# Rebalancing of degree sums and high/low chunk splits between ScalarE and VectorE in the row sweep, with the sweep's tail folded into the first column turn

A Trainium2 kernel in raw Bass, reviewed for correctness before it was run.

## The reference

~~~python
import numpy as np
import jax
import jax.numpy as jnp
def _softmax(x, axis=-1):
    return jax.nn.softmax(x, axis=axis)
def _gelu(x):
    return jax.nn.gelu(x, approximate=True)
def _silu(x):
    return jax.nn.silu(x)
def _sigmoid(x):
    return jax.nn.sigmoid(x)
def _layernorm(x, axis=-1, eps=1e-05):
    m = jnp.mean(x, axis=axis, keepdims=True)
    v = jnp.var(x, axis=axis, keepdims=True)
    return (x - m) / jnp.sqrt(v + eps)
def _scatter_add(tgt, idx, src, axis=0):
    return tgt.at[idx].add(src)
def _segment_sum(src, seg, n):
    return jax.ops.segment_sum(src, seg, n)
kernel_name = 'mk_adj_resnorm_d1_adj_r2_5ab0a3'
def setup_inputs(seed: int=0):
    np.random.seed(seed)
    _w = jnp.asarray
    def _rec_inputs():
        import jax
        import jax.numpy as jnp
        _gk = jax.random.key(seed)
        x = -0.0002928 + 1 * jax.random.normal(jax.random.fold_in(_gk, 1), (8192, 256), jnp.float32)
        _a = jax.random.bernoulli(jax.random.fold_in(_gk, 2), 0.00195312, (8192, 8192))
        _a = jnp.logical_or(_a, jnp.swapaxes(_a, -1, -2))
        _a = jnp.logical_or(_a, jnp.eye(8192, dtype=bool))
        _af = _a.astype(jnp.float32)
        _af = _af * jax.random.uniform(jax.random.fold_in(_gk, 3), (8192, 8192), jnp.float32, 0.05, 1)
        adj = _af
        return (x, adj)
    x, adj = _rec_inputs()
    def _L0_gnn_setup():
        import jax, jax.numpy as jnp
        import numpy as np
        EPS = 1e-08
        key = jax.random.key(seed)
        k1, k2, k3, k4 = jax.random.split(key, 4)
        N, IN, OUT = (4096, 256, 256)
        x = jax.random.normal(k1, (N, IN), dtype=jnp.float32)
        adj = jax.random.uniform(k2, (N, N), dtype=jnp.float32)
        W = jax.random.normal(k3, (OUT, IN), dtype=jnp.float32) * (1.0 / np.sqrt(IN))
        b = jax.random.normal(k4, (OUT,), dtype=jnp.float32) * 0.01
        return {'x': x, 'adj': adj, 'W': W, 'b': b}
    _L0_gnn_all = _L0_gnn_setup()
    _L0_gnn_in = {k: v for k, v in _L0_gnn_all.items() if k in ('W', 'b')}
    del _L0_gnn_all
    return {'x': x, 'adj': adj, 'L0_gnn_W': _L0_gnn_in['W'], 'L0_gnn_b': _L0_gnn_in['b']}
def reference(x, adj, L0_gnn_W, L0_gnn_b):
    import jax
    import jax.numpy as jnp
    def _L0_gnn_ref(x, adj, W, b):
        import jax, jax.numpy as jnp
        import numpy as np
        EPS = 1e-08
        deg = adj.sum(axis=1)
        dis = (deg + EPS) ** (-0.5)
        a_norm = dis[:, None] * adj * dis[None, :]
        h = a_norm @ x
        return h @ W.T + b
    x = _layernorm(x + _L0_gnn_ref(x, adj, L0_gnn_W, L0_gnn_b), axis=-1)
    return x
_drawn_inputs = setup_inputs
def setup_inputs(seed=0):
    import zlib
    import numpy as np
    out = dict(_drawn_inputs(seed))
    spreads = {}
    factors = {'L0_gnn_b': 6.272}
    for name, (base, spread) in spreads.items():
        noise = np.random.default_rng([zlib.crc32(name.encode()), seed]).standard_normal(out[name].shape)
        drawn = base * np.exp(spread * noise) if base else spread * noise
        out[name] = jnp.asarray(drawn.astype(out[name].dtype))
    for name, factor in factors.items():
        out[name] = (out[name] * factor).astype(out[name].dtype)
    return out
~~~

## The kernel before

This version passed the check below.

~~~python
import concourse.bass as bass
from concourse import mybir
from concourse.alu_op_type import AluOpType as ALU
from contextlib import ExitStack
F32 = mybir.dt.float32
F32R = mybir.dt.float32r
ACT = mybir.ActivationFunctionType
AX_X = mybir.AxisListType.X
P = 128
N = 8192
D = 256
Q = 32
PANELS = N // P
TILES = 8
CHUNKS = PANELS // TILES
GROUPS = CHUNKS
CW = TILES * P
QUARTERS = 4
QW = N // QUARTERS
QT = QW // P
ROWGROUPS = P // Q
RING = 3
DEG_EPS = 1e-8
NORM_EPS = 1e-5
FIRST_CHUNKS = TILES * sum(range(GROUPS))
FIRST_PANELS = PANELS - TILES
TURN = CHUNKS + 1
FOLD_AFTER = 0
SPREAD_AFTER, SAVE_AFTER, DEGREES_AFTER, Y_AFTER = 0, 1, 3, 5
def rows_base(g):
    return TILES * sum(range(g))
def cols_base(g):
    return FIRST_CHUNKS + TILES * TURN * g
def ring_slot(t, period):
    return 1 if period > 1 and period % RING == 1 and t == period - 1 else t % RING
def ring_distances():
    periods = [("rows", g, g) for g in range(1, GROUPS)] + [("cols", g, TURN) for g in range(GROUPS // 2)]
    used, n, found = {}, 0, {}
    for sweep, g, period in periods:
        least = [RING] * period
        for _ in range(TILES):
            for t in range(period):
                slot = ring_slot(t, period)
                least[t] = min(least[t], n - used.get(slot, -RING))
                used[slot] = n
                n += 1
        found[sweep, g] = least
    return found
def gnn_kernel(nc, adj_rows, adj_cols, x, x_t, w_t, bias, out, partial):
    x_panels = x.rearrange("(n p) d -> n p d", p=P)
    out_panels = out.rearrange("(n p) d -> n p d", p=P)
    ctx = ExitStack()
    with ctx:
        def sb(name, shape, dt=F32):
            return ctx.enter_context(nc.sbuf_tensor(name, shape, dt))
        def sem(name):
            return ctx.enter_context(nc.semaphore(name))
        raw = sb("raw", [P, QUARTERS, QW])
        tr = sb("tr", [P, 2, CW])
        hi = sb("hi", [P, RING, CW], F32R)
        lo = sb("lo", [P, RING, CW], F32R)
        y = sb("y", [P, PANELS, 2 * D], F32R)
        wt_sb = sb("wt_sb", [P, 2, D])
        xt_sb = sb("xt_sb", [P, 2, P])
        bias_sb = sb("bias_sb", [P, D])
        same_row = sb("same_row", [P, Q])
        minus_half = sb("minus_half", [P, 1])
        ones = sb("ones", [P, 1])
        sums = sb("sums", [P, 2, QUARTERS, ROWGROUPS])
        row_sum = sb("row_sum", [P, ROWGROUPS])
        spread = sb("spread", [P, ROWGROUPS, Q])
        deg_col = sb("deg_col", [P, 1])
        dis = sb("dis", [P, PANELS])
        spill = sb("spill", [P, D])
        raw_more = sb("raw_more", [P, CW])
        res = tr[:, 0, :].rearrange("p (i j d) -> p i j d", i=2, j=2)
        part = tr[:, 1, :].rearrange("p (i j d) -> p i j d", i=2, j=2)
        z = sb("z", [P, 2, D])
        stats = sb("stats", [P, 6])
        mean_var = sb("mean_var", [P, 2])
        var_eps = sb("var_eps", [P, 1])
        rstd = sb("rstd", [P, 1])
        prod = ctx.enter_context(nc.psum_tensor("prod", [P, 2, 2 * D], F32))
        y_ps = ctx.enter_context(nc.psum_tensor("y_ps", [P, 2 * D], F32))
        deg_ps = ctx.enter_context(nc.psum_tensor("deg_ps", [P, 2 * D], F32))
        unused = ctx.enter_context(nc.psum_tensor("unused", [P, ROWGROUPS, QW // ROWGROUPS], F32))
        rows_in = [sem(f"rows_in{k}") for k in range(QUARTERS)]
        cols_in = [sem(f"cols_in{k}") for k in range(TURN)]
        const_in = sem("const_in")
        xt_in = sem("xt_in")
        res_in = sem("res_in")
        consts_made = sem("consts_made")
        summed = [sem(f"summed{k}") for k in range(QUARTERS)]
        transposed = sem("transposed")
        hi_done = sem("hi_done")
        lo_done = sem("lo_done")
        chunk_used = sem("chunk_used")
        row_sum_done = sem("row_sum_done")
        spread_done = sem("spread_done")
        fold_done = sem("fold_done")
        deg_done = sem("deg_done")
        dis_done = sem("dis_done")
        y_ps_done = sem("y_ps_done")
        y_hi_done = sem("y_hi_done")
        y_done = sem("y_done")
        half_read = sem("half_read")
        prod_read = sem("prod_read")
        spill_out = sem("spill_out")
        res_done = sem("res_done")
        z_done = sem("z_done")
        stats_done = sem("stats_done")
        mean_var_done = sem("mean_var_done")
        var_done = sem("var_done")
        rstd_done = sem("rstd_done")
        out_done = sem("out_done")
        out_stored = [sem(f"out_stored{j}") for j in range(2)]
        block = ctx.enter_context(nc.Block())
        def wait_apart(eng, semaphore, count):
            eng.compute_val(count)
            eng.wait_ge(consts_made, 3 + ROWGROUPS)
            eng.wait_ge(semaphore, count)
        def raw_chunk(slot):
            return raw[:, slot // 2, slot % 2 * CW:(slot % 2 + 1) * CW] if slot < CHUNKS else raw_more[:, :]
        distances = ring_distances()
        def turn_chunk(g, t):
            return (0, g + t) if t < CHUNKS - g else (1, t - 1)
        def turn_panels(g, i):
            return g * TILES + i, (GROUPS - 1 - g) * TILES + i
        def res_loads(g, i):
            return (3 * TILES if g > 0 else 0) + max(g - 1, 0) * 4 * TILES + (4 if g > 0 else 3) * (i + 1)
        @block.sync
        def _(sp):
            def load_quarter(p, k):
                sp.dma_start(raw[:, k, :], adj_rows[p, k, :, :]).then_inc(rows_in[k], 16)
            def wait_quarter_used(g, p, q, k):
                wait_apart(sp, summed[k], p + 1)
                if g > 2 * k:
                    wait_apart(sp, transposed, rows_base(g) + q * g + min(g, 2 * k + 2))
            for k in range(QUARTERS):
                load_quarter(0, k)
            for g in range(GROUPS):
                last = g == GROUPS - 1
                with sp.Fori(0, TILES - 1 if last else TILES) as q:
                    p = g * TILES + q
                    for k in range(QUARTERS):
                        wait_quarter_used(g, p, q, k)
                        load_quarter(p + 1, k)
            def load_chunk(g, i, t):
                j, c = turn_chunk(g, t)
                sp.dma_start(raw_chunk(t), adj_cols[turn_panels(g, i)[j], c, :, :]).then_inc(cols_in[t], 16)
            def load_res(g, i):
                turn = g * TILES + i
                if not isinstance(turn, int) or turn > 0:
                    wait_apart(sp, res_in, 16 * res_loads(g, i - 1))
                if not isinstance(turn, int) or turn > 1:
                    wait_apart(sp, z_done, 2 * turn - 2)
                for j, p in enumerate(turn_panels(g, i)):
                    sp.dma_start(res[:, i % 2, j, :], x_panels[p, :, :]).then_inc(res_in, 16)
                    if g > 0 or j > 0:
                        sp.dma_start(part[:, i % 2, j, :], partial[p, :, :]).then_inc(res_in, 16)
            load_chunk(0, 0, TURN - 1)
            for t in range(CHUNKS):
                if t % 2 == 0:
                    wait_quarter_used(GROUPS - 1, PANELS - 1, TILES - 1, t // 2)
                load_chunk(0, 0, t)
            sp.wait_ge(lo_done, FIRST_CHUNKS)
            sp.wait_ge(spill_out, 16 * FIRST_PANELS)
            load_res(0, 0)
            def load_turn(g, i):
                for t in range(TURN):
                    wait_apart(sp, lo_done, cols_base(g) + (i - 1) * TURN + t + 1)
                    load_chunk(g, i, t)
                    if t == 2:
                        load_res(g, i)
            load_turn(0, 1)
            for g in range(GROUPS // 2):
                with sp.Fori(2 if g == 0 else 0, TILES) as i:
                    load_turn(g, i)
        @block.gpsimd
        def _(pool):
            pool.dma_start(wt_sb[:, :, :], w_t).then_inc(const_in, 16)
            pool.dma_start(bias_sb[:, :], bias).then_inc(const_in, 16)
            pool.dma_start(xt_sb[:, :, :], x_t[0, :, :, :]).then_inc(xt_in, 16)
            pool.memset(minus_half[:, :], -0.5).then_inc(consts_made, 1)
            pool.memset(ones[:, :], 1.0).then_inc(consts_made, 1)
            pool.memset(same_row[:, :], 0.0).then_inc(consts_made, 1)
            for a in range(ROWGROUPS):
                pool.wait_ge(consts_made, 3 + a)
                pool.affine_select(out=same_row[:, :], in_=same_row[:, :], compare_op=ALU.not_equal, fill=1.0,
                                   base=-Q * a, pattern=[[-1, Q]], channel_multiplier=1).then_inc(consts_made, 1)
            def powers(p):
                wait_apart(pool, deg_done, p + 1)
                pool.tensor_tensor(dis[:, bass.ds(p, 1)], deg_col[:, :], minus_half[:, :], ALU.pow)\
                    .then_inc(dis_done, 1)
            def store_partial(p):
                pool.wait_ge(prod_read, p - TILES + 1)
                pool.dma_start(partial[p, :, :], spill[:, :]).then_inc(spill_out, 16)
            def load_xt(p):
                pool.wait_ge(y_ps_done, p)
                pool.dma_start(xt_sb[:, :, :], x_t[p, :, :, :]).then_inc(xt_in, 16)
            with pool.Fori(1, TILES + 1) as p:
                powers(p - 1)
                load_xt(p)
            with pool.Fori(TILES + 1, PANELS) as p:
                powers(p - 1)
                load_xt(p)
                store_partial(p - 1)
            powers(PANELS - 1)
            store_partial(PANELS - 1)
            def add_bias(g, i):
                wait_apart(pool, res_in, 16 * res_loads(g, i))
                for j in range(2):
                    pool.tensor_tensor(res[:, i % 2, j, :], res[:, i % 2, j, :], bias_sb[:, :], ALU.add)\
                        .then_inc(res_done, 1)
            def finish(g, i):
                for j, p in enumerate(turn_panels(g, i)):
                    done = 2 * (g * TILES + i) + j + 1
                    pool.wait_ge(var_done, done)
                    pool.tensor_tensor(rstd[:, :], var_eps[:, :], minus_half[:, :], ALU.pow).then_inc(rstd_done, 1)
                    pool.wait_ge(out_done, done)
                    pool.dma_start(out_panels[p, :, :], z[:, j, :]).then_inc(out_stored[j], 16)
            for g in range(GROUPS // 2):
                with pool.Fori(0, TILES) as i:
                    add_bias(g, i)
                    finish(g, i)
            for j in range(2):
                pool.wait_ge(out_stored[j], 16 * PANELS // 2)
        @block.scalar
        def _(act):
            def sum_quarter(p, k):
                act.wait_ge(rows_in[k], 16 * (p + 1))
                if k > 0:
                    act.wait_ge(summed[k - 1], p + 1)
                elif not isinstance(p, int) or p > 0:
                    act.wait_ge(summed[QUARTERS - 1], p)
                for r in range(ROWGROUPS):
                    ins = act.activation(unused[:, r, :], raw[:, k, r * QW // ROWGROUPS:(r + 1) * QW // ROWGROUPS],
                                         ACT.Copy, accum_out=sums[:, p % 2, k, r:r + 1])
                ins.then_inc(summed[k], 1)
            def high_part(src, n, slot, distance):
                used = n - distance + 1
                if not isinstance(used, int) or used > 0:
                    act.wait_ge(chunk_used, used)
                act.activation(hi[:, slot, :], src, ACT.Copy).then_inc(hi_done, 1)
            def y_high(p):
                act.wait_ge(dis_done, p + 1)
                act.wait_ge(y_ps_done, p + 1)
                act.activation(y[:, p, 0:D], y_ps[:, 0:D], ACT.Copy, scale=dis[:, bass.ds(p, 1)])\
                    .then_inc(y_hi_done, 1)
            def rows_panel(g, q):
                p, n0 = g * TILES + q, rows_base(g) + q * g
                if not isinstance(p, int) or p > 1:
                    act.wait_ge(row_sum_done, p - 1)
                for k in range(QUARTERS):
                    sum_quarter(p, k)
                    for c in range(2 * k, min(g, 2 * k + 2)):
                        act.wait_ge(transposed, n0 + c + 1)
                        high_part(tr[:, c % 2, :], n0 + c, ring_slot(c, g), distances["rows", g][c])
                    if k == 2 and (not isinstance(p, int) or p > 0):
                        y_high(p - 1)
            for g in range(GROUPS):
                peeled = {0: 2, 1: 1}.get(g, 0)
                for q in range(peeled):
                    rows_panel(g, q)
                with act.Fori(peeled, TILES) as q:
                    rows_panel(g, q)
            y_high(PANELS - 1)
            for g in range(GROUPS // 2):
                with act.Fori(0, TILES) as i:
                    for t in range(TURN):
                        act.wait_ge(cols_in[t], 16 * (g * TILES + i + 1))
                        high_part(raw_chunk(t), cols_base(g) + i * TURN + t, ring_slot(t, TURN),
                                  distances["cols", g][t])
        @block.vector
        def _(dve):
            dve.wait_ge(consts_made, 3 + ROWGROUPS)
            def transpose(g, n0, c):
                split = n0 + c - 1 if c >= 2 else n0
                if not isinstance(split, int) or split > 0:
                    dve.wait_ge(lo_done, split)
                k, h = c // 2, c % 2 * TILES
                blocks = raw[:, k, :].rearrange("p (r t c) -> p t r c", r=ROWGROUPS, c=Q)[:, h:h + TILES]
                dve.transpose(tr[:, c % 2, :].rearrange("p (t r c) -> p t r c", t=TILES, c=Q), blocks)\
                    .then_inc(transposed, 1)
            def low_part(src, n, slot):
                dve.wait_ge(hi_done, n + 1)
                dve.tensor_tensor(lo[:, slot, :], src, hi[:, slot, :].bitcast(F32), ALU.subtract)\
                    .then_inc(lo_done, 1)
            def spread_sums(p):
                for k in range(QUARTERS):
                    dve.wait_ge(summed[k], p + 1)
                dve.tensor_reduce(row_sum[:, :], sums[:, p % 2, :, :].rearrange("p k r -> p r k"), AX_X, ALU.add)\
                    .then_inc(row_sum_done, 1)
                dve.wait_ge(row_sum_done, p + 1)
                if not isinstance(p, int) or p > 0:
                    dve.wait_ge(fold_done, p)
                dve.tensor_tensor(spread[:, :, :], same_row[:, None, :].to_broadcast([P, ROWGROUPS, Q]),
                                  row_sum[:, :, None].to_broadcast([P, ROWGROUPS, Q]), ALU.mult)\
                    .then_inc(spread_done, 1)
            def degrees(p):
                dve.wait_ge(fold_done, p + 1)
                if not isinstance(p, int) or p > 0:
                    dve.wait_ge(dis_done, p)
                dve.tensor_scalar(deg_col[:, :], deg_ps[:, 0:1], DEG_EPS, None, ALU.add).then_inc(deg_done, 1)
            def y_low(p):
                dve.wait_ge(y_hi_done, p + 1)
                dve.scalar_tensor_tensor(out=y[:, p, D:2 * D], in0=y_ps[:, 0:D], scalar=dis[:, bass.ds(p, 1)],
                                         in1=y[:, p, 0:D].bitcast(F32), op0=ALU.mult, op1=ALU.subtract)\
                    .then_inc(y_done, 1)
            def save_partial(p, chunks):
                m = p - TILES
                dve.wait_ge(chunk_used, chunks)
                if not isinstance(m, int) or m > 0:
                    dve.wait_ge(spill_out, 16 * m)
                dve.tensor_copy(spill[:, :], prod[:, p % 2, D:2 * D]).then_inc(half_read, 1)
                dve.wait_ge(half_read, m + 1)
                dve.tensor_tensor(spill[:, :], prod[:, p % 2, 0:D], spill[:, :], ALU.add).then_inc(prod_read, 1)
            def rows_panel(g, q, with_last, with_partial):
                p, n0 = g * TILES + q, rows_base(g) + q * g
                def next_transpose(c):
                    if c % 2 == 0:
                        dve.wait_ge(rows_in[c // 2], 16 * (p + 1))
                    transpose(g, n0, c)
                if g > 0:
                    next_transpose(0)
                for c in range(max(g, 1)):
                    last = c >= g - 1
                    if c + 1 < g:
                        next_transpose(c + 1)
                    if g > 0:
                        low_part(tr[:, c % 2, :], n0 + c, ring_slot(c, g))
                    if with_last and c == SPREAD_AFTER:
                        spread_sums(p - 1)
                    if with_partial and (c == SAVE_AFTER or last and c < SAVE_AFTER):
                        save_partial(p - 1, n0)
                    if with_last and (c == DEGREES_AFTER or last and c < DEGREES_AFTER):
                        degrees(p - 1)
                    if with_last and (c == Y_AFTER or last and c < Y_AFTER):
                        y_low(p - 1)
            for g in range(GROUPS):
                peeled = 2 if g <= 1 else 0
                for q in range(peeled):
                    rows_panel(g, q, with_last=g + q > 0, with_partial=g * q > 0)
                with dve.Fori(peeled, TILES) as q:
                    rows_panel(g, q, with_last=True, with_partial=g > 0)
            spread_sums(PANELS - 1)
            degrees(PANELS - 1)
            y_low(PANELS - 1)
            save_partial(PANELS - 1, FIRST_CHUNKS)
            def add_up(g, i, j):
                p, seq = turn_panels(g, i)[j], 2 * (g * TILES + i) + j
                m = FIRST_PANELS + seq
                chunks = cols_base(g) + i * TURN + (CHUNKS - g if j == 0 else TURN)
                ours = part[:, i % 2, j, :]
                dve.wait_ge(chunk_used, chunks)
                dve.wait_ge(res_done, seq + 1)
                if g > 0 or not isinstance(i, int) or i > 0:
                    dve.wait_ge(out_stored[j], 16 * (g * TILES + i))
                if g > 0 or j > 0:
                    dve.tensor_tensor(ours, prod[:, j, D:2 * D], ours, ALU.add).then_inc(half_read, 1)
                else:
                    dve.tensor_copy(ours, prod[:, j, D:2 * D]).then_inc(half_read, 1)
                dve.wait_ge(half_read, m + 1)
                dve.tensor_tensor(ours, prod[:, j, 0:D], ours, ALU.add).then_inc(prod_read, 1)
                dve.wait_ge(prod_read, m + 1)
                dve.scalar_tensor_tensor(out=z[:, j, :], in0=ours, scalar=dis[:, bass.ds(p, 1)],
                                         in1=res[:, i % 2, j, :], op0=ALU.mult, op1=ALU.add).then_inc(z_done, 1)
                wait_apart(dve, z_done, seq + 1)
                dve.bn_stats(stats[:, :], z[:, j, :]).then_inc(stats_done, 1)
                wait_apart(dve, stats_done, seq + 1)
                dve.bn_aggr(mean_var[:, :], stats[:, :]).then_inc(mean_var_done, 1)
                dve.wait_ge(mean_var_done, seq + 1)
                dve.tensor_scalar(var_eps[:, :], mean_var[:, 1:2], NORM_EPS, None, ALU.add).then_inc(var_done, 1)
            def normalise(g, i, j):
                dve.wait_ge(rstd_done, 2 * (g * TILES + i) + j + 1)
                dve.tensor_scalar(z[:, j, :], z[:, j, :], mean_var[:, 0:1], rstd[:, :], ALU.subtract, ALU.mult)\
                    .then_inc(out_done, 1)
            def cols_turn(g, i, with_last):
                for t in range(TURN):
                    low_part(raw_chunk(t), cols_base(g) + i * TURN + t, ring_slot(t, TURN))
                    for j in range(2):
                        end = CHUNKS - g if j == 0 else TURN
                        for place, step in ((end + 1, add_up), (end + 2, normalise)):
                            if place == t:
                                step(g, i, j)
                            elif place - TURN == t and with_last:
                                step(g, i - 1, j)
            for g in range(GROUPS // 2):
                cols_turn(g, 0, False)
                if g == 0:
                    cols_turn(0, 1, True)
                with dve.Fori(2 if g == 0 else 1, TILES) as i:
                    cols_turn(g, i, True)
                for j in range(2):
                    end = CHUNKS - g if j == 0 else TURN
                    for place, step in ((end + 1, add_up), (end + 2, normalise)):
                        if place >= TURN:
                            step(g, TILES - 1, j)
        @block.tensor
        def _(pe):
            def fold_sums(p):
                pe.wait_ge(spread_done, p + 1)
                if not isinstance(p, int) or p > 0:
                    pe.wait_ge(deg_done, p)
                pe.matmul(deg_ps[:, 0:1], spread[:, :, :].rearrange("p r c -> p (r c)"), ones[:, :],
                          start=True, stop=True).then_inc(fold_done, 1)
            def x_w(p):
                pe.wait_ge(xt_in, 16 * (p + 1))
                if not isinstance(p, int) or p > 0:
                    pe.wait_ge(y_done, p)
                for h in range(2):
                    ins = pe.matmul(y_ps[:, 0:D], xt_sb[:, h, :], wt_sb[:, h, :], start=h == 0, stop=h == 1)
                ins.then_inc(y_ps_done, 1)
            def multiply(bank, n, slot, c, first, last):
                pe.wait_ge(lo_done, n + 1)
                for t in range(TILES):
                    tile = c * TILES + t
                    cols = slice(t * P, (t + 1) * P)
                    def by_high(stop):
                        return pe.matmul(prod[:, bank, :], hi[:, slot, cols], y[:, tile, :],
                                         start=first and t == 0, stop=stop)
                    def by_low():
                        return pe.matmul(prod[:, bank, D:2 * D], lo[:, slot, cols], y[:, tile, 0:D],
                                         start=False, stop=False)
                    if t < TILES - 1:
                        by_high(False)
                        by_low()
                    else:
                        by_low()
                        by_high(last).then_inc(chunk_used, 1)
            def rows_panel(g, q, with_last):
                p, n0 = g * TILES + q, rows_base(g) + q * g
                m = p - TILES
                if with_last and g <= 1:
                    fold_sums(p - 1)
                    x_w(p - 1)
                if g > 0 and (not isinstance(m, int) or m > 1):
                    pe.wait_ge(prod_read, m - 1)
                for c in range(g):
                    if c == g - 1:
                        pe.wait_ge(y_done, TILES * g)
                    multiply(p % 2, n0 + c, ring_slot(c, g), c, c == 0, c == g - 1)
                    if g > 1 and c == FOLD_AFTER:
                        fold_sums(p - 1)
                        x_w(p - 1)
            pe.wait_ge(const_in, 32)
            for g in range(GROUPS):
                peeled = 2 if g <= 1 else 0
                for q in range(peeled):
                    rows_panel(g, q, with_last=g + q > 0)
                with pe.Fori(peeled, TILES) as q:
                    rows_panel(g, q, with_last=True)
            fold_sums(PANELS - 1)
            x_w(PANELS - 1)
            for g in range(GROUPS // 2):
                with pe.Fori(0, TILES) as i:
                    for t in range(TURN):
                        j, c = turn_chunk(g, t)
                        if t in (0, CHUNKS - g):
                            pe.wait_ge(prod_read, FIRST_PANELS + 2 * (g * TILES + i) + j - 1)
                        if c == CHUNKS - 1:
                            pe.wait_ge(y_done, PANELS)
                        multiply(j, cols_base(g) + i * TURN + t, ring_slot(t, TURN), c,
                                 t in (0, CHUNKS - g), c == CHUNKS - 1)
def kernel(x, adj, L0_gnn_W, L0_gnn_b):
    import numpy as _np
    import concourse.bacc as _bacc
    from concourse import mybir as _mybir
    from concourse.bass_utils import run_bass_kernel_spmd as _run
    x, adj, w, b = (_np.asarray(a) for a in (x, adj, L0_gnn_W, L0_gnn_b))
    arrays = {
        "adj_rows": _np.ascontiguousarray(
            adj.reshape(PANELS, ROWGROUPS, Q, QUARTERS, QT, ROWGROUPS, Q).transpose(0, 3, 5, 2, 1, 4, 6)
        ).reshape(PANELS, QUARTERS, P, QW),
        "adj_cols": _np.ascontiguousarray(
            adj.reshape(PANELS, P, CHUNKS, TILES, P).transpose(0, 2, 4, 3, 1)
        ).reshape(PANELS, CHUNKS, P, CW),
        "x": _np.ascontiguousarray(x),
        "x_t": _np.ascontiguousarray(x.reshape(PANELS, P, 2, P).transpose(0, 3, 2, 1)),
        "w_t": _np.ascontiguousarray(w.reshape(D, 2, P).transpose(2, 1, 0)),
        "bias": _np.ascontiguousarray(_np.broadcast_to(b, (P, D))),
    }
    nc = _bacc.Bacc("TRN2", target_bir_lowering=False, num_devices=1)
    f32 = _mybir.dt.float32
    ins = {k: nc.dram_tensor(k, a.shape, f32, kind="ExternalInput").ap() for k, a in arrays.items()}
    out = nc.dram_tensor("out", (N, D), f32, kind="ExternalOutput").ap()
    partial = nc.dram_tensor("partial", (PANELS, P, D), f32).ap()
    gnn_kernel(nc, out=out, partial=partial, **ins)
    r = _run(nc, [arrays], core_ids=[0])
    return r.results[0]["out"]
~~~

## The change

In the early row groups ScalarE carries most of the work, so VectorE now takes quarters 0 and 2 of the degree sums for groups 0 to 2 and quarter 0 for group 3, chosen by `dve_sums`. ScalarE's high-part splits are spread evenly between its four quarter sums by `split_by`, instead of two chunks per quarter. The last panel's degree, partial save and y computation move inside the first column turn. The closing steps of each column group run inside the next group's first turn, so the engines do not drain at these boundaries.

~~~diff
--- before.py
+++ after.py
@@ -26,8 +26,12 @@
 FIRST_PANELS = PANELS - TILES
 TURN = CHUNKS + 1
 FOLD_AFTER = 0
 SPREAD_AFTER, SAVE_AFTER, DEGREES_AFTER, Y_AFTER = 0, 1, 3, 5
+def dve_sums(g):
+    return (0, 2) if g <= 2 else (0,) if g == 3 else ()
+def split_by(g, k):
+    return -(-(k + 1) * g // QUARTERS)
 def rows_base(g):
     return TILES * sum(range(g))
 def cols_base(g):
     return FIRST_CHUNKS + TILES * TURN * g
@@ -226,12 +230,13 @@
             for j in range(2):
                 pool.wait_ge(out_stored[j], 16 * PANELS // 2)
         @block.scalar
         def _(act):
-            def sum_quarter(p, k):
+            def sum_quarter(g, p, k):
                 act.wait_ge(rows_in[k], 16 * (p + 1))
-                if k > 0:
-                    act.wait_ge(summed[k - 1], p + 1)
+                before = [j for j in range(k) if j not in dve_sums(g)]
+                if before:
+                    act.wait_ge(summed[before[-1]], p + 1)
                 elif not isinstance(p, int) or p > 0:
                     act.wait_ge(summed[QUARTERS - 1], p)
                 for r in range(ROWGROUPS):
                     ins = act.activation(unused[:, r, :], raw[:, k, r * QW // ROWGROUPS:(r + 1) * QW // ROWGROUPS],
@@ -251,10 +256,11 @@
                 p, n0 = g * TILES + q, rows_base(g) + q * g
                 if not isinstance(p, int) or p > 1:
                     act.wait_ge(row_sum_done, p - 1)
                 for k in range(QUARTERS):
-                    sum_quarter(p, k)
-                    for c in range(2 * k, min(g, 2 * k + 2)):
+                    if k not in dve_sums(g):
+                        sum_quarter(g, p, k)
+                    for c in range(split_by(g, k - 1), split_by(g, k)):
                         act.wait_ge(transposed, n0 + c + 1)
                         high_part(tr[:, c % 2, :], n0 + c, ring_slot(c, g), distances["rows", g][c])
                     if k == 2 and (not isinstance(p, int) or p > 0):
                         y_high(p - 1)
@@ -263,15 +269,19 @@
                 for q in range(peeled):
                     rows_panel(g, q)
                 with act.Fori(peeled, TILES) as q:
                     rows_panel(g, q)
-            y_high(PANELS - 1)
+            def cols_turn(g, i):
+                for t in range(TURN):
+                    act.wait_ge(cols_in[t], 16 * (g * TILES + i + 1))
+                    high_part(raw_chunk(t), cols_base(g) + i * TURN + t, ring_slot(t, TURN),
+                              distances["cols", g][t])
+                    if (g, t) == (0, 1) and isinstance(i, int):
+                        y_high(PANELS - 1)
+            cols_turn(0, 0)
             for g in range(GROUPS // 2):
-                with act.Fori(0, TILES) as i:
-                    for t in range(TURN):
-                        act.wait_ge(cols_in[t], 16 * (g * TILES + i + 1))
-                        high_part(raw_chunk(t), cols_base(g) + i * TURN + t, ring_slot(t, TURN),
-                                  distances["cols", g][t])
+                with act.Fori(1 if g == 0 else 0, TILES) as i:
+                    cols_turn(g, i)
         @block.vector
         def _(dve):
             dve.wait_ge(consts_made, 3 + ROWGROUPS)
             def transpose(g, n0, c):
@@ -285,8 +295,12 @@
             def low_part(src, n, slot):
                 dve.wait_ge(hi_done, n + 1)
                 dve.tensor_tensor(lo[:, slot, :], src, hi[:, slot, :].bitcast(F32), ALU.subtract)\
                     .then_inc(lo_done, 1)
+            def sum_quarter(p, k):
+                dve.wait_ge(rows_in[k], 16 * (p + 1))
+                dve.tensor_reduce(sums[:, p % 2, k, :], raw[:, k, :].rearrange("p (r c) -> p r c", r=ROWGROUPS),
+                                  AX_X, ALU.add).then_inc(summed[k], 1)
             def spread_sums(p):
                 for k in range(QUARTERS):
                     dve.wait_ge(summed[k], p + 1)
                 dve.tensor_reduce(row_sum[:, :], sums[:, p % 2, :, :].rearrange("p k r -> p r k"), AX_X, ALU.add)\
@@ -330,24 +344,25 @@
                     if g > 0:
                         low_part(tr[:, c % 2, :], n0 + c, ring_slot(c, g))
                     if with_last and c == SPREAD_AFTER:
                         spread_sums(p - 1)
+                    if c == 0 and dve_sums(g):
+                        sum_quarter(p, 0)
                     if with_partial and (c == SAVE_AFTER or last and c < SAVE_AFTER):
                         save_partial(p - 1, n0)
                     if with_last and (c == DEGREES_AFTER or last and c < DEGREES_AFTER):
                         degrees(p - 1)
                     if with_last and (c == Y_AFTER or last and c < Y_AFTER):
                         y_low(p - 1)
+                    if last and 2 in dve_sums(g):
+                        sum_quarter(p, 2)
             for g in range(GROUPS):
                 peeled = 2 if g <= 1 else 0
                 for q in range(peeled):
                     rows_panel(g, q, with_last=g + q > 0, with_partial=g * q > 0)
                 with dve.Fori(peeled, TILES) as q:
                     rows_panel(g, q, with_last=True, with_partial=g > 0)
             spread_sums(PANELS - 1)
-            degrees(PANELS - 1)
-            y_low(PANELS - 1)
-            save_partial(PANELS - 1, FIRST_CHUNKS)
             def add_up(g, i, j):
                 p, seq = turn_panels(g, i)[j], 2 * (g * TILES + i) + j
                 m = FIRST_PANELS + seq
                 chunks = cols_base(g) + i * TURN + (CHUNKS - g if j == 0 else TURN)
@@ -374,29 +389,35 @@
             def normalise(g, i, j):
                 dve.wait_ge(rstd_done, 2 * (g * TILES + i) + j + 1)
                 dve.tensor_scalar(z[:, j, :], z[:, j, :], mean_var[:, 0:1], rstd[:, :], ALU.subtract, ALU.mult)\
                     .then_inc(out_done, 1)
-            def cols_turn(g, i, with_last):
+            def finish(g, i, t, before):
+                for (of_g, of_i), place in ((before, t + TURN), ((g, i), t)):
+                    for j in range(2):
+                        end = CHUNKS - of_g if j == 0 else TURN
+                        if of_i is not None and place == end + 1:
+                            add_up(of_g, of_i, j)
+                        if of_i is not None and place == end + 2:
+                            normalise(of_g, of_i, j)
+            def cols_turn(g, i, before):
                 for t in range(TURN):
                     low_part(raw_chunk(t), cols_base(g) + i * TURN + t, ring_slot(t, TURN))
-                    for j in range(2):
-                        end = CHUNKS - g if j == 0 else TURN
-                        for place, step in ((end + 1, add_up), (end + 2, normalise)):
-                            if place == t:
-                                step(g, i, j)
-                            elif place - TURN == t and with_last:
-                                step(g, i - 1, j)
+                    finish(g, i, t, before)
+                    if before[1] is None:
+                        if t == 0:
+                            degrees(PANELS - 1)
+                        if t == 1:
+                            save_partial(PANELS - 1, FIRST_CHUNKS)
+                        if t == 3:
+                            y_low(PANELS - 1)
             for g in range(GROUPS // 2):
-                cols_turn(g, 0, False)
+                cols_turn(g, 0, (g - 1, TILES - 1) if g > 0 else (0, None))
                 if g == 0:
-                    cols_turn(0, 1, True)
+                    cols_turn(0, 1, (0, 0))
                 with dve.Fori(2 if g == 0 else 1, TILES) as i:
-                    cols_turn(g, i, True)
-                for j in range(2):
-                    end = CHUNKS - g if j == 0 else TURN
-                    for place, step in ((end + 1, add_up), (end + 2, normalise)):
-                        if place >= TURN:
-                            step(g, TILES - 1, j)
+                    cols_turn(g, i, (g, i - 1))
+            for j, step in ((1, add_up), (1, normalise)):
+                step(GROUPS // 2 - 1, TILES - 1, j)
         @block.tensor
         def _(pe):
             def fold_sums(p):
                 pe.wait_ge(spread_done, p + 1)
~~~

## The check

The check is the build for the chip, then a run in the instruction-level simulator with its race detector on. The run must end, and the outputs must be finite and agree with the reference within bounds. The ways it can end:

A. it passes
B. a data race: two accesses to the same memory (SBUF, PSUM or DRAM) that nothing orders, a PSUM bank conflict among them
C. a semaphore race: a wait that different increments can meet, or an increment or clear that is not ordered with a wait and can change what the wait sees
D. deadlock or hang: instructions wait on each other for ever, whether the build finds the cycle, the simulator stops, or the run times out
E. NaN or inf turns up in an output or on the way
F. wrong values: finite, but they differ from the reference by more than the check allows
G. a read of memory that was never written or still holds another tile's data, or an access out of bounds
H. the build refuses the kernel: no space, an operand or instruction that the hardware rules do not allow, or a check of the builder such as low-precision accumulation
I. the chip stops the program with an error

## The review, before the run

**Sums shared by two engines.** `sums[:, p % 2, k, :]` is now written by ScalarE or VectorE.
- The reader, `spread_sums`, waits on all four `summed[k]`.
- Reuse two panels later is covered. ScalarE waits `row_sum_done >= p - 1`; VectorE has passed its own `row_sum_done` wait in `spread_sums`.
- The `(r c)` view gives the same four 512-column runs that ScalarE sums.

**`summed[k]` counts.** There is one increment per panel and quarter.
- Quarter 0 changes incrementer at p=32, quarter 2 at p=24. ScalarE first waits for `rows_in[k]` of that panel, and its load was issued after SP saw the VectorE increment. The increments are ordered.

**`unused` PSUM banks.** `before` picks the last quarter ScalarE itself summed, else `summed[3] >= p`. Quarter 3 always belongs to ScalarE, so each bank's rewrite is ordered.

**`raw` reuse.** SP still waits `summed[k]` and `transposed` before reloading. VectorE's quarter-2 sum at the end of panel p only delays the loads of p+1. No cycle there.

**Column tail.**
- In turn (0,0), `degrees(63)` follows low part 0 and `y_high(63)` follows high part 1. `y_low(63)` follows low part 3, ahead of the `y_done >= 64` wait at c=7. This order is acyclic.
- `save_partial(63)` supplies `prod_read` 56, first needed by TensorE at t=8.
- Across groups, `before=(g-1, 7)` gives, at g=1, add_up j=0 at t=0, normalise j=0 then add_up j=1 at t=1, and normalise j=1 at t=2; at g=2 and g=3 the j=0 steps come one and two places earlier, and the j=1 steps at the same t. The final pair is done after the loop. Each step occurs once.

**New place of the high parts.** This deserves the least trust. ScalarE runs `y_high(p - 1)` after the chunks of k=2, so any chunk assigned to k=3 now waits behind it. `y_high(p - 1)` waits `dis_done >= p`, which Pool's `powers(p - 1)` produces after `deg_done >= p`. VectorE produces that in `degrees(p - 1)`, placed after `low_part` of chunk min(3, g-1). So every chunk up to min(3, g-1) must be split at k ≤ 2.

`split_by(g, k)` is ceil((k+1)g/4). Chunk to k:
- g=1: 0→0. g=2: 0→0, 1→2. g=3: 0→0, 1→1, 2→2. All safe.
- g=4: 0→0, 1→1, 2→2, **3→3**.
- g=5: 3→2, 4→3. g=6: 3 and 4→2, 5→3. g=7: 2 and 3→1, 6→3. Safe, since `degrees` needs only chunk 3.

Work out g=4, q=0: p=32 and n0 = `rows_base(4)` = 48.
1. ScalarE splits chunks 0, 1 and 2, so `hi_done` = 51. It then enters `y_high(31)` and waits `dis_done >= 32`.
2. Pool's `powers(31)` waits `deg_done >= 32`.
3. VectorE finishes low parts 0, 1 and 2. At c=3 it first calls `low_part` with n=51, which runs `dve.wait_ge(hi_done, n + 1)`, that is 52. `degrees(31)` comes after it in the same iteration (`c == DEGREES_AFTER`).
4. `hi_done` 52 is the chunk-3 split, which ScalarE reaches only after `y_high(31)` and `sum_quarter` of quarter 3.

ScalarE waits for Pool, Pool for VectorE, VectorE for ScalarE. `degrees(31)` occurs nowhere else, no other instruction increments `dis_done` or `hi_done`, and each engine's queue runs in order. The old code split chunk 3 at k=1, ahead of `y_high`, so it had no such cycle.

**Before panel 32.** In groups 0 to 3 ScalarE never waits directly on a VectorE quarter sum, and `degrees` is always reachable. No race or unwritten read found there. The new `tensor_reduce` is fp32 to fp32 with matching shapes, so the build has no evident reason to refuse it.

Chances: A 3%, B 2%, C 2%, D 90%, E 0.5%, F 1%, G 0.5%, H 1%, I 0%.

Forecast: D

## The result

The version deadlocked.

~~~text
DeadlockException: Deadlock detected!
simulate(): machine quiescent with 6 timeline(s) still parked — deadlock:
  core 0 I-2014: parked on SemWait { wait: SyncWait { sync_type: semaphore, id: 129, ant_name: Some("dis_done"), wait_mode: sem_ge_reg, wait_value: None, wait_reg: Some("Activation_tmp_1899") }, receive_overhead_ns: 4 }
  core 0 I-3419: parked on SemWait { wait: SyncWait { sync_type: semaphore, id: 122, ant_name: Some("hi_done"), wait_mode: sem_ge_reg, wait_value: None, wait_reg: Some("DVE_tmp_3416") }, receive_overhead_ns: 7 }
  core 0 I-3421: parked on DeviceAcquire { device: Engine { engine: DVE, component: WAIT_STAGE }, role: OTHER, parts: DeviceParts { mask: 65535, mode: 0 } }
  core 0 I-5068: parked on SemWait { wait: SyncWait { sync_type: semaphore, id: 132, ant_name: Some("y_done"), wait_mode: sem_ge_imm, wait_value: Some(32), wait_reg: None }, receive_overhead_ns: 12 }
  core 0 I-6366: parked on SemWait { wait: SyncWait { sync_type: semaphore, id: 120, ant_name: Some("summed3"), wait_mode: sem_ge_reg, wait_value: None, wait_reg: Some("SP_tmp_229") }, receive_overhead_ns: 0 }
  core 0 I-6450: parked on SemWait { wait: SyncWait { sync_type: semaphore, id: 128, ant_name: Some("deg_done"), wait_mode: sem_ge_reg, wait_value: None, wait_reg: Some("Pool_Pool___fori_1131_i_snap_1134") }, receive_overhead_ns: 8 }
  Core 0: ACT waits for PL, PL waits for DVE, DVE waits for ACT.
  The program has branches, so an instruction said to be still to come may never run.
  Core 0: ACT is stuck at I-2014 (EventSemaphore, just before kernel.py:253): dis_done (Sem129) is 31 and must be >= 32. PL I-1138 (TensorTensor, kernel.py:197) adds 1 on each pass of its loop, and PL is stuck in that loop at I-6450; 1 more instruction would add to it.
  Core 0: PL is stuck at I-6450 (FusedRegOps, just before kernel.py:197): deg_done (Sem128) is 31 and must be >= 32. DVE I-3422 (TensorScalarPtr, kernel.py:318) would add 1, but comes 2 instructions after I-3419, where DVE is stuck; 4 more instructions would add to it.
  Core 0: DVE is stuck at I-3419 (TensorTensor, kernel.py:297): hi_done (Sem122) is 51 and must be >= 52. ACT I-1940 (Activation, kernel.py:249) adds 1 on each pass of its loop, and ACT is stuck in that loop at I-2014; 66 more instructions would add to it.
  Core 0: SP is stuck at I-6366 (FusedRegOps, just before kernel.py:138): summed3 (Sem120) is 32 and must be >= 33. ACT I-2055 (Activation, kernel.py:242) would add 1, but comes 11 instructions after I-2014, where ACT is stuck; 3 more instructions would add to it.
[cut]
~~~

## The repair

A later version passed the same check. Against the failing version:

~~~diff
--- before.py
+++ after.py
@@ -26,7 +26,7 @@
 FIRST_PANELS = PANELS - TILES
 TURN = CHUNKS + 1
 FOLD_AFTER = 0
-SPREAD_AFTER, SAVE_AFTER, DEGREES_AFTER, Y_AFTER = 0, 1, 3, 5
+SPREAD_AFTER, SAVE_AFTER, DEGREES_AFTER, Y_AFTER = 0, 1, 2, 5
 def dve_sums(g):
     return (0, 2) if g <= 2 else (0,) if g == 3 else ()
 def split_by(g, k):
~~~

## Why

**The lines.** The changed loop on ScalarE is `for c in range(split_by(g, k - 1), split_by(g, k)):`. It sits ahead of `if k == 2 and (not isinstance(p, int) or p > 0):`, which calls `y_high(p - 1)`. For g=4, `split_by` gives 1, 2, 3, 4 for k = 0 to 3, so chunk 3 is split at k=3, after `y_high(p - 1)`. The old range `range(2 * k, min(g, 2 * k + 2))` split chunks 2 and 3 at k=1, before it.

**Code order, first trip of group 4 (p=32, n0 = `rows_base(4)` = 48).**
- ScalarE: split chunks 0, 1 and 2, then `y_high(31)`, then the quarter 3 sum, then split chunk 3.
- Pool: `powers(31)` waits for `deg_done` and then increments `dis_done`.
- VectorE: `low_part` of chunks 0, 1 and 2, then `low_part` of chunk 3, then `degrees(31)` in the same iteration, because `DEGREES_AFTER` is 3.

**The cycle.** Three splits bring `hi_done` to 51. `y_high(31)` waits for `dis_done >= 32`. Pool waits for `deg_done >= 32`, which `degrees(31)` would supply. VectorE is held before it in `dve.wait_ge(hi_done, n + 1)` with n=51, so it needs 52. The 52nd split lies behind `y_high(31)` on ScalarE. The tool prints the same three counts: "dis_done (Sem129) is 31 and must be >= 32", "deg_done (Sem128) is 31 and must be >= 32", "hi_done (Sem122) is 51 and must be >= 52", and "ACT waits for PL, PL waits for DVE, DVE waits for ACT".

**Parked outside the cycle.** TensorE waits for `y_done` 32 in `pe.wait_ge(y_done, TILES * g)`. `y_low(31)` would supply it, and that call follows `degrees(31)` on VectorE. SP waits for `summed3` to reach 33, which is the quarter 3 sum of panel 32, behind `y_high(31)` on ScalarE.

**The repair.** The whole diff is one line: `DEGREES_AFTER` goes from 3 to 2. For g=4, `degrees(31)` now follows `low_part` of chunk 2, which needs only `hi_done` 51, and ScalarE has reached that before `y_high(31)`. Of the two waits inside `degrees(31)`, the one for `fold_done` depends on TensorE's `fold_sums(31)`, which comes after chunk 0 because `FOLD_AFTER` is 0, and the one for `dis_done` asks for 31, which the tool shows was reached.

This is a cure and not a silencing, since no wait is dropped. `degrees` now needs chunks up to min(2, g-1). `split_by(g, 2)` is ceil(3g/4), which is at least 3 for every g from 3 up. For g = 1 and 2 the last chunk is split at k = 0 and 2, and at k = 2 the split still comes before `y_high`. So every needed split precedes `y_high` in every group.

Only g=4 is changed in a way that matters here. For g=3 `degrees` already followed chunk 2, as the last chunk. For g from 5 to 7 it moves earlier, where the old place was already reachable by the arithmetic.

The changes to `dve_sums`, `finish` and the column turns take no part in this cycle: `dve_sums(4)` is empty, and the column sweep had not begun.

**Not settled.** The failing run stopped at panel 32, so it says nothing of groups 5 to 7 or the column tail in that version. The later version's pass covers them with `DEGREES_AFTER` at 2. No timing is shown, so the gain in balance is unknown.

## On a chip

The same cycle would hang a chip: the waits are the program's own, and the engines named run their instructions in order. The page "Debugging Trainium Hangs" of the Trainium skill lists an unsatisfiable set of semaphore waits among the usual causes of a kernel hang, with the execute ending in a timeout; no run on a chip is shown.

## The review in hindsight

The review was right in letter and cause. The deciding step was to turn the new position of the splits into a condition, "every chunk up to min(3, g-1) must be split at k ≤ 2", and then to tabulate `split_by` for each g, which left only "**3→3**" at g=4. Its predicted counts, `hi_done` 51 against 52 and `dis_done` and `deg_done` short of 32, are the ones the tool printed.

One sentence is too strong: "no other instruction increments `dis_done` or `hi_done`". The tool reports that "66 more instructions would add to it" for `hi_done` and one more for `dis_done`. What holds is that those that could still supply the missing count are on the same stuck engines, behind the waits. The conclusion does not change.

## What to carry to other kernels

When work is moved across a wait in one engine's queue, list what now stands behind that wait, and follow the wait's producer through the other engines to see whether it needs any of it. Where positions come from a formula, tabulate it for every value of the parameter: here one group out of seven closed the cycle. A placement constant on one engine (`DEGREES_AFTER`) and a split on another (`split_by`) form one condition and must be checked together when either changes.
